# A change to a kernel

A Trainium2 kernel in raw Bass. Each change is traced through the code before it is run; then its result is given, and at the end why.

## The inputs

From the reference program:

~~~python
kernel_name = 'mk_conv_preact_d4_conv_nchw16_e4bbe3'
~~~

The reference program's inputs, by name, type and shape:

~~~text
x: float32 [16, 16, 256, 256]
L0_conv_weight: float32 [16, 16, 3, 3]
L1_conv_W1: float32 [4, 1, 3, 3]
L1_conv_b1: float32 [4]
L1_conv_Wred: float32 [1, 4, 1, 1]
L1_conv_bred: float32 [1]
L1_conv_Wspan: float32 [9, 1, 1, 1]
L1_conv_bspan: float32 [9]
L1_conv_W2: float32 [16, 64, 3, 3]
L1_conv_b2: float32 [16]
L1_conv_Weca: float32 [3]
L2_conv_w: float32 [16]
L2_conv_b: float32 [1]
~~~

## The kernel

This version passes the check below. Parts that the changes do not touch are left out, as marked.

~~~python
from contextlib import ExitStack
import concourse.bass as bass
from concourse import mybir
IMAGES, CHANNELS, SIDE = 16, 16, 256
FEATURES = 4
BLOCK = 8
BLOCKS = SIDE // BLOCK
HALF = BLOCKS // 2
PAD = SIDE + 2
PIXELS = SIDE * SIDE
PAIRS = BLOCKS // 2
P = 128
GROUPS = 4
ROW_N = CHANNELS * PAD
EULER = 2.718281828459045
XSLOTS = 2
WINDOW = 6
WINDOWS = 21
RING = 16
UNITS = 16
TAPS = 6
def window_pairs(s):
    if s == 0:
        return [(slot, slot) for slot in range(4)]
    if s == WINDOWS - 1:
        return [(slot, 3 * s + 1 + slot) for slot in range(4)]
    return [(slot, 3 * s + slot) for slot in range(1, 4)]
def last_window(u):
    return min((4 * u + 4) // 3, WINDOWS - 1)
def pass_table():
    table, done, steps = {}, 0, WINDOWS + 1
    ready = [TAPS * sum(last_window(u) + 3 <= s for u in range(UNITS)) for s in range(steps)]
    total, first = ready[-1], next(s for s in range(steps) if ready[s])
    for s in range(steps):
        for part in range(2):
            goal = (total * (2 * (s - first) + part + 1) + 2 * (steps - first) - 1) // (2 * (steps - first))
            upto = max(done, min(ready[s], goal))
            table[s, part] = [(k // TAPS, k % TAPS) for k in range(done, upto)]
# ... lines 39 to 41 left out
PASSES, REST = pass_table()
def build(nc, x, consts, n_scr, out):
    f32 = mybir.dt.float32
    ALU = mybir.AluOpType
    ACT = mybir.ActivationFunctionType
    AX = mybir.AxisListType
    ctx = ExitStack()
    with ctx:
        def sb(name, shape):
            return ctx.enter_context(nc.sbuf_tensor(name, shape, f32))
        def sem(name):
            return ctx.enter_context(nc.semaphore(name))
        xt = sb("xt", [P, XSLOTS * BLOCKS, PAD])
        rt = sb("rt", [P, 3, 2, GROUPS * PAD])
        hs = sb("hs", [P, 2 * BLOCK * PAD])
        near_t = sb("near_t", [P, RING, PAD])
        near_b = sb("near_b", [P, RING + 2, PAD])
        ft = sb("ft", [P, 2, GROUPS, PAD])
        fb = sb("fb", [P, 2, GROUPS, SIDE])
        ti = sb("ti", [P, 2, GROUPS, SIDE])
        qt = sb("qt", [P, 2, GROUPS, SIDE])
# ... lines 63 to 65 left out
        yt = ti[:, :, :, :].rearrange("p a g w -> p (a g w)").rearrange("p (k w) -> p k w", w=512)
        junk = [hs[:, SIDE * k:SIDE * (k + 1)] for k in range(16)]
        junk += [t[:, a, g, :] for t in (qt, fb) for a in range(2) for g in range(GROUPS)]
        ct = sb("ct", [P, 2, 512])
        w0 = sb("w0", [P, 4, P])
        w0s = sb("w0s", [P, 4, P])
        w1 = sb("w1", [P, 3, 32])
        wq = sb("wq", [P, 32])
        wab = sb("wab", [P, 2, 2, 3, 32])
        w2 = sb("w2", [P, 2, TAPS, 32])
# ... lines 76 to 79 left out
        bcol = sb("bcol", [P, 6])
# ... lines 81 to 83 left out
        mvh, gsh, tvh = sb("mvh", [P, 2]), sb("gsh", [P, 4]), sb("tvh", [P, 4])
# ... lines 85 to 112 left out
        psum = ctx.enter_context(nc.psum_tensor("psum", [P, 8, 512], f32))
# ... lines 114 to 116 left out
        x_wrapped = sem("x_wrapped")
# ... lines 118 to 126 left out
        r_loaded = [sem(f"r_{k}_loaded") for k in range(3)]
        f_summed, ft_made, fb_made = sem("f_summed"), sem("ft_made"), sem("fb_made")
        q_summed, q_made = sem("q_summed"), sem("q_made")
        ab_summed, ab_mult, ti_made = sem("ab_summed"), sem("ab_mult"), sem("ti_made")
        nt_loaded = [sem("near_t_even_loaded"), sem("near_t_odd_loaded")]
        nb_loaded = [sem("near_b_even_loaded"), sem("near_b_odd_loaded")]
        c_summed, c_used = sem("c_summed"), sem("c_used")
# ... lines 134 to 140 left out
        swap_summed, coef3_ready, out_stored = sem("swap_summed"), sem("coef3_ready"), sem("out_stored")
        out_made = [sem("out_top_made"), sem("out_bottom_made")]
        MADE = 6
        HALO_DMAS, OUT_DMAS, R_DMAS = 9, 8, 8
        def need(eng, on, value):
            if value > 0:
                eng.wait_ge(on, value)
        def landed(bottom, w):
            dmas = 0
            for v in range(w % 2, w + 1, 2):
                dmas += len(window_pairs(v % WINDOWS)) + (bottom and v % WINDOWS == 0)
            return 16 * dmas
        LANDED = [[landed(bottom, w) for w in range(IMAGES * WINDOWS)] for bottom in (False, True)]
        def blocks(img, b, n):
            at = (img % XSLOTS) * BLOCKS + b
            return xt[:, at:at + n, 1:SIDE + 1]
# ... lines 157 to 165 left out
        def _(sp):
# ... lines 167 to 172 left out
            def load_x(n, k):
                need(sp, x_loaded[k % 2], (n * (PAIRS // 2) + k // 2) * 32)
                for b in (2 * k, 2 * k + 1):
                    src = x[n:n + 1, :, b * BLOCK:(b + 1) * BLOCK, :]
                    sp.dma_start(xt[:, (n % XSLOTS) * BLOCKS + b, 1:SIDE + 1],
                                 bass.AP(src.tensor, src.offset, [[SIDE, BLOCK], [PIXELS, CHANNELS], [1, SIDE]])
                                 ).then_inc(x_loaded[k % 2], 16)
            def load_halo(n, half):
                b0 = (n % XSLOTS) * BLOCKS + half * HALF
                wrap = (n % XSLOTS) * BLOCKS + (1 - half) * (BLOCKS - 1)
                for dx in range(3):
                    up, down = 32 * dx, 32 * dx + 16
                    last, first, cols = xt[112:128, :, :], xt[0:16, :, :], slice(dx, dx + SIDE)
                    if half == 0:
                        parts = [(up, 1, last, b0, HALF - 1), (up, 0, last, wrap, 1), (down, 0, first, b0 + 1, HALF)]
                    else:
                        parts = [(up, 0, last, b0 - 1, HALF), (down, 0, first, b0 + 1, HALF - 1), (down, HALF - 1, first, wrap, 1)]
                    for at, b, rows, src, n_blocks in parts:
                        sp.dma_start(halo[half][at:at + 16, b:b + n_blocks, :],
                                     rows[:, src:src + n_blocks, cols]).then_inc(halo_loaded[half], 16)
            def near_top(i, s):
                w = i * WINDOWS + s
                sp.wait_ge(ti_made, w + 1)
                for slot, pair in window_pairs(s):
                    need(sp, c_summed, i * UNITS + ((pair - RING) // 4 + 1 if pair >= RING else 0))
                    sp.dma_start(near_t[:, pair % RING, 1:SIDE + 1], ti[slot::4, w % 2, :, :]).then_inc(nt_loaded[w % 2], 16)
            def phase_a(i, n):
                for s in range(WINDOWS + 1):
                    if s > 0:
                        near_top(i, s - 1)
                    if n is not None:
                        if s == 1:
                            need(sp, out_stored, i * OUT_DMAS * 16)
                        if 1 <= s <= PAIRS:
                            load_x(n, s - 1)
                        if s == PAIRS + 2:
                            sp.wait_ge(x_wrapped, (n + 1) * 2)
                            load_halo(n, 0)
                if n is not None:
                    sp.wait_ge(f_summed, (i + 1) * WINDOWS * 2)
                    load_halo(n, 1)
            def phase_b(t, n):
                if n is not None:
                    for k in range(4):
                        sp.wait_ge(n_made, n * 6 + (2, 4, 5, 6)[k])
                        sp.dma_start(n_scr[8 * BLOCK * k + 1:8 * BLOCK * (k + 1) + 1, :]
                                     .rearrange("(b r) (c w) -> (r c) b w", r=BLOCK, c=CHANNELS),
                                     n_stage[:, k % 2, 0:8, :]).then_inc(n_stored[k % 2], 16)
                if t is not None:
                    for half in range(2):
                        sp.wait_ge(out_made[half], (t + 1) * HALF)
                    for r in range(BLOCK):
                        at = (t % XSLOTS) * BLOCKS
                        sp.dma_start(out[t:t + 1, :, r:SIDE:BLOCK, :].rearrange("a c b w -> (a c) b w"),
                                     xt[16 * r:16 * r + 16, at:at + BLOCKS, 1:SIDE + 1]).then_inc(out_stored, 16)
# ... lines 228 to 238 left out
        def _(pool):
# ... lines 240 to 245 left out
            def rstd(img, k, src):
                pool.wait_ge(var_ready[k], img + 1)
                nc.gpsimd.tensor_tensor(rs[k][:, :], src[:, 2:4], expo[:, :], ALU.pow).then_inc(rstd_ready[k], 1)
            def load_r(i, s):
                w = i * WINDOWS + s
                need(pool, f_summed, 2 * (w - 2))
                for half in range(2):
                    for g in range(GROUPS):
                        src = n_scr[half * (SIDE // 2) + WINDOW * s:half * (SIDE // 2) + WINDOW * s + 10, g * GROUPS * PAD:]
                        pool.dma_start(rt[32 * g:32 * g + 30, w % 3, half, 0:GROUPS * PAD - 2],
                                       bass.AP(src.tensor, src.offset, [[ROW_N, 10], [1, 3], [1, GROUPS * PAD - 2]])
                                       ).then_inc(r_loaded[w % 3], 16)
            def near_bottom(i, s):
                w = i * WINDOWS + s
                pool.wait_ge(fb_made, 2 * w + 2)
                for slot, pair in window_pairs(s):
                    need(pool, c_summed, i * UNITS + ((pair - RING) // 4 + 1 if pair >= RING else 0))
                    kept = {0: [RING], 1: [1, RING + 1]}.get(pair, [pair % RING])
                    for at in kept:
                        pool.dma_start(near_b[:, at, 1:SIDE + 1], fb[slot::4, w % 2, :, :]).then_inc(nb_loaded[w % 2], 16)
            def phase_a(i, n):
                for half in range(2):
                    pool.wait_ge(n_stored[half], (i + 1) * 32)
                load_r(i, 0)
                load_r(i, 1)
                for s in range(WINDOWS + 1):
                    if s + 2 < WINDOWS:
                        load_r(i, s + 2)
                    if s > 0:
                        near_bottom(i, s - 1)
                    if n is not None and s == WINDOWS - 1:
                        rstd(n, 0, tvh)
            def phase_b(t, n):
                if t is not None:
                    pool.wait_ge(glog_ready, t + 1)
                    nc.gpsimd.tensor_tensor(gexp[:, :], euler[:, :], glog[:, :], ALU.pow).then_inc(gexp_ready, 1)
                    rstd(t, 2, tvt)
                if n is not None:
                    rstd(n, 1, tvh)
                if t is not None:
                    nc.gpsimd.memset(acc[:, :], 0.0).then_inc(acc_added, 1)
                    for k in range(PAIRS):
                        pool.wait_ge(acc_added, t * (PAIRS + 1) + k + 1)
                        pool.wait_ge(y_added, t * PAIRS + k + 1)
                        nc.gpsimd.tensor_tensor(acc[:, :].rearrange("p (b w) -> p b w", w=SIDE), acc[:, :].rearrange("p (b w) -> p b w", w=SIDE),
                                                blocks(t, 2 * k, 2), ALU.add).then_inc(acc_added, 1)
                    rstd(t, 3, tvt)
# ... lines 293 to 295 left out
        def _(pe):
            pe.wait_ge(consts_in, 144)
            pe.wait_ge(const_made, MADE)
            def group_stats(img, k, small, mv, mats):
                pe.wait_ge(stat_ready[k], img + 1)
                for m, mat in enumerate(mats):
                    last = nc.tensor.matmul(small[:, 2 * m:2 * m + 2], avg[:, mat, :], mv[:, :], start=True, stop=True)
                last.then_inc(group_ready[k], 1)
            def conv1(i, s, turn):
                w = i * WINDOWS + s
                if turn == 0:
                    pe.wait_ge(r_loaded[w % 3], (w // 3 + 1) * R_DMAS * 16)
                need(pe, ft_made, 2 * w + turn)
                need(pe, fb_made, 2 * w + turn)
                for half in range(2):
                    kind = 0 if half == 0 else 1 if s < WINDOWS - 1 else 2
                    for g in range(GROUPS):
                        for a in range(2):
                            row = 32 * (2 * turn + a)
                            last = nc.tensor.matmul(psum[32 * g:32 * g + 32, a, SIDE * half:SIDE * (half + 1)], w1[row:row + 30, kind, :],
                                                    rt[row:row + 30, w % 3, half, g * PAD:g * PAD + SIDE], start=True, stop=True)
                last.then_inc(f_summed, 1)
            def reduce(i, s):
                w = i * WINDOWS + s
                pe.wait_ge(fb_made, 2 * w + 2)
                need(pe, ti_made, w)
                for c in range(GROUPS):
                    for g in range(GROUPS):
                        last = nc.tensor.matmul(psum[32 * c:32 * c + 32, 4 + g, 0:SIDE], wq[32 * g:32 * g + 32, :],
                                                fb[32 * g:32 * g + 32, w % 2, c, :], start=True, stop=True)
                last.then_inc(q_summed, 1)
            def spans(i, s):
                w = i * WINDOWS + s
                pe.wait_ge(ft_made, 2 * w + 2)
                pe.wait_ge(q_made, w + 1)
                for k in range(2):
                    for dx in range(3):
                        for c in range(GROUPS):
                            for g in range(GROUPS):
                                last = nc.tensor.matmul(psum[32 * c:32 * c + 32, 4 + g, SIDE * k:SIDE * (k + 1)],
                                                        wab[32 * g:32 * g + 32, int(s == WINDOWS - 1), k, dx, :],
                                                        ft[32 * g:32 * g + 32, w % 2, c, dx:dx + SIDE], start=(dx == 0), stop=(dx == 2))
                last.then_inc(ab_summed, 1)
            def conv2(i, u, k):
                bank = psum[:, 2 + u % 2, :]
                if k == 0:
                    w = i * WINDOWS + last_window(u)
                    for v in (w - 1, w):
                        need(pe, nt_loaded[v % 2], LANDED[0][v])
                        need(pe, nb_loaded[v % 2], LANDED[1][v])
                    need(pe, c_used, i * UNITS + u - 1)
                for s in range(4):
                    ring, kind, v = ((near_t, 0, 2 * u + s) if s < 2 else (near_b, 1, 2 * u + s - 2))
                    tap = (k + 3 * kind) % TAPS
                    e, dx = tap // 3, tap % 3
                    rows = 32 * s
                    at = (2 * v + e + kind) % RING
                    if kind == 1 and v == 31:
                        step = 17 if e else 1
                        last = nc.tensor.matmul(bank[rows:rows + 32, :], w2[:, kind, tap, :], ring[:, at:at + step + 1:step, dx:dx + SIDE],
                                                start=(k == 0), stop=(k == TAPS - 1))
                    elif at + 1 < RING:
                        last = nc.tensor.matmul(bank[rows:rows + 32, :], w2[:, kind, tap, :], ring[:, at:at + 2, dx:dx + SIDE],
                                                start=(k == 0), stop=(k == TAPS - 1))
                    else:
                        for j, slot in enumerate((at, 0)):
                            last = nc.tensor.matmul(bank[rows:rows + 32, SIDE * j:SIDE * (j + 1)], w2[:, kind, tap, :],
                                                    ring[:, slot, dx:dx + SIDE], start=False, stop=(k == TAPS - 1 and j == 1))
                if u == UNITS - 1 and k == TAPS - 2:
                    for d in range(3):
                        nc.tensor.matmul(bank[32:64, SIDE:2 * SIDE], w2[:, 1, 3 + d, :], near_b[:, RING, d:d + SIDE], start=False, stop=False)
                        nc.tensor.matmul(bank[96:128, SIDE:2 * SIDE], w2[:, 0, d, :], near_t[:, 0, d:d + SIDE], start=False, stop=False)
                if k == TAPS - 1:
                    last.then_inc(c_summed, 1)
# ... lines 370 to 372 left out
            def head_bias(n):
                if n is not None:
                    pe.wait_ge(w0_ready, (n + 1) * 4)
                    for k in range(3):
                        nc.tensor.matmul(small_h[:, 8:9], w0s[:, k, :], gsh[:, 0:1], start=(k == 0), stop=False)
                    nc.tensor.matmul(small_h[:, 8:9], w0s[0:96, 3, :], gsh[0:96, 2:3], start=False, stop=True).then_inc(bias0_ready, 1)
            def tail_logit(t):
                pe.wait_ge(ti_made, (t + 1) * WINDOWS)
                pe.wait_ge(pool_ready, t + 1)
                nc.tensor.matmul(small_t[:, 0:1], avg[:, 4, :], pooled[:, 0:1], start=True, stop=True).then_inc(logit_ready, 1)
            def tail_bias(t):
                pe.wait_ge(wl_ready, (t + 1) * 2)
                nc.tensor.matmul(small_t[:, 4:5], wl[:, :], ab[:, 1:2], start=True, stop=True).then_inc(bias2_ready, 1)
            def phase_a(i, n):
                if i > 0:
                    pe.wait_ge(vs_made, i)
                    pe.wait_ge(y_used, i * PAIRS)
                for s in range(WINDOWS + 1):
                    if s < WINDOWS:
                        conv1(i, s, 0)
                    if s > 0:
                        spans(i, s - 1)
                    if s < WINDOWS:
                        conv1(i, s, 1)
                    for u, k in PASSES[s, 0]:
                        conv2(i, u, k)
                    if s < WINDOWS:
                        reduce(i, s)
                    for u, k in PASSES[s, 1]:
                        conv2(i, u, k)
                    if s == WINDOWS - 1:
                        pe.wait_ge(ft_made, (i + 1) * WINDOWS * 2)
                        head_groups(n)
                head_bias(n)
# ... lines 407 to 460 left out
        def _(act):
# ... lines 462 to 464 left out
            def features(i, s, turn):
                w = i * WINDOWS + s
                act.wait_ge(f_summed, 2 * w + turn + 1)
                if turn == 0:
                    need(act, ab_summed, w - 1)
                    need(act, q_summed, w - 1)
                    if w >= 2:
                        act.wait_ge(nb_loaded[w % 2], LANDED[1][w - 2])
                nc.scalar.activation(ft[:, w % 2, 2 * turn:2 * turn + 2, 1:SIDE + 1], psum[:, 0:2, 0:SIDE],
                                     ACT.Mish, bias=bcol[:, 3:4]).then_inc(ft_made, 1)
                col = 4 if s < WINDOWS - 1 else 5
                nc.scalar.activation(fb[:, w % 2, 2 * turn:2 * turn + 2, :], psum[:, 0:2, SIDE:2 * SIDE],
                                     ACT.Mish, bias=bcol[:, col:col + 1]).then_inc(fb_made, 1)
            def reduced(i, s):
                w = i * WINDOWS + s
                act.wait_ge(q_summed, w + 1)
                need(act, ti_made, w - 1)
                nc.scalar.activation(qt[:, w % 2, :, :], psum[:, 4:8, 0:SIDE], ACT.Relu, bias=bcol[:, 0:1]).then_inc(q_made, 1)
            def output(i, u):
                act.wait_ge(c_summed, i * UNITS + u + 1)
                nc.scalar.activation(ct[:, u % 2, :], psum[:, 2 + u % 2, :], ACT.Mish, bias=bcol[:, 2:3],
                                     accum_out=msum[:, u:u + 1]).then_inc(c_used, 1)
            def outputs(i, passes):
                for u, k in passes:
                    if k == TAPS - 1:
                        output(i, u)
# ... lines 491 to 497 left out
            def phase_a(i, n):
                for s in range(WINDOWS + 1):
                    if s < WINDOWS:
                        features(i, s, 0)
                        features(i, s, 1)
                    outputs(i, PASSES[s, 0])
                    if s < WINDOWS:
                        reduced(i, s)
                    outputs(i, PASSES[s, 1])
                    if n is not None and s == PAIRS + 2:
                        wrap(n)
            def phase_b(t, n):
                if t is not None:
                    outputs(t, REST)
                if n is not None:
                    act.wait_ge(n_coef, n + 1)
                    for k in range(4):
                        if k >= 2:
                            act.wait_ge(n_stored[k % 2], n * 32 + 16)
                        else:
                            nc.scalar.activation(n_stage[:, k, 0:8, 0:PAD:PAD - 1], zero[:, 0:16].rearrange("p (b w) -> p b w", w=2),
                                                 ACT.Copy).then_inc(n_made, 1)
                        nc.scalar.activation(n_stage[:, k % 2, 0:8, 1:SIDE + 1], blocks(n, 8 * k, 8),
                                             ACT.Identity, scale=sv_new[:, 2:3], bias=sv_new[:, 3:4]).then_inc(n_made, 1)
                if t is not None:
                    act.wait_ge(coef2_ready, t + 1)
                    for k in range(PAIRS):
                        act.wait_ge(y_summed, t * PAIRS + k + 1)
                        if k >= 4:
                            act.wait_ge(y_added, t * PAIRS + k - 3)
                        nc.scalar.activation(yt[:, k % 4, :], psum[:, 2 + k % 2, :],
                                             ACT.Identity, scale=inv[:, :], bias=binv[:, :]).then_inc(y_used, 1)
                        nc.scalar.activation(blocks(t, 2 * k, 2), blocks(t, 2 * k, 2),
                                             ACT.Identity, scale=ad[:, 0:1], bias=cst[:, :]).then_inc(x2_made, 1)
                    act.wait_ge(coef3_ready, t + 1)
                    for b in range(HALF, BLOCKS):
                        nc.scalar.activation(blocks(t, b, 1), blocks(t, b, 1), ACT.Identity,
                                             scale=osc[:, b:b + 1], bias=obi[:, b:b + 1]).then_inc(out_made[1], 1)
# ... lines 536 to 538 left out
        def _(dve):
            V = nc.vector
# ... lines 541 to 545 left out
            HEAD, TAIL = 0, 1
            def link(side, ins):
                linked[side] += 1
                ins.then_inc(chain[side], 1)
                dve.wait_ge(chain[side], linked[side])
# ... lines 551 to 567 left out
            def inverted(i, s):
                w = i * WINDOWS + s
                dve.wait_ge(q_made, w + 1)
                if w >= 2:
                    dve.wait_ge(nt_loaded[w % 2], LANDED[0][w - 2])
                dve.wait_ge(ab_summed, w + 1)
                V.tensor_tensor(ti[:, w % 2, :, :], psum[:, 4:8, 0:SIDE], qt[:, w % 2, :, :], ALU.mult).then_inc(ab_mult, 1)
                dve.wait_ge(ab_mult, w + 1)
                V.tensor_tensor(ti[:, w % 2, :, :], psum[:, 4:8, SIDE:2 * SIDE], ti[:, w % 2, :, :], ALU.add).then_inc(ti_made, 1)
            def x_moments(n, k):
                dve.wait_ge(x_loaded[k % 2], (n * (PAIRS // 2) + k // 2 + 1) * 32)
                V.bn_stats(bnx[:, k, :], blocks(n, 2 * k, 2)).then_inc(x_stats, 1)
# ... lines 580 to 588 left out
            def head_bias(n):
                dve.wait_ge(bias0_ready, n + 1)
                V.tensor_scalar(nb0[:, :], small_h[:, 8:9], -1.0, None, ALU.mult).then_inc(nb0_ready, 1)
# ... lines 592 to 615 left out
            def phase_a(i, n):
                for s in range(WINDOWS + 1):
                    if s > 0:
                        inverted(i, s - 1)
                    if n is not None:
                        if 3 <= s < 3 + PAIRS:
                            x_moments(n, s - 3)
                        if s == 3 + PAIRS:
                            head_moments(n)
                        if s == WINDOWS - 1:
                            head_weights(n)
                if n is not None:
                    head_bias(n)
# ... lines 629 to 737 left out
    w1 = np.zeros((P, 3, 32), np.float32)
    wq = np.zeros((P, 32), np.float32)
    wab = np.zeros((P, 2, 2, 3, 32), np.float32)
    w2 = np.zeros((P, 2, TAPS, 32), np.float32)
    bcol = np.zeros((P, 6), np.float32)
# ... lines 743 to 755 left out
    def paired(f, l, last):
        slot, par = divmod(l - 1 if last else l + 1, 2)
        return 8 * f + 4 * par + slot
    for g in range(GROUPS):
        at = 32 * g
# ... lines 761 to 816 left out
def kernel(x, L0_conv_weight, L1_conv_W1, L1_conv_b1, L1_conv_Wred, L1_conv_bred, L1_conv_Wspan, L1_conv_bspan,
# ... lines 818 to 826 left out
    x_ap = nc.dram_tensor("x_dram", [IMAGES, CHANNELS, SIDE, SIDE], f32, kind="ExternalInput").ap()
    consts = {}
    for name, a in _weights(*weights).items():
        arrays[name + "_dram"] = a
        consts[name] = nc.dram_tensor(name + "_dram", a.shape, f32, kind="ExternalInput").ap()
    n_scr = nc.dram_tensor("normalised", [SIDE + 2, ROW_N], f32, kind="Internal").ap()
    out = nc.dram_tensor("out_dram", [IMAGES, CHANNELS, SIDE, SIDE], f32, kind="ExternalOutput").ap()
# ... lines 834 to 837 left out
~~~

## The check

Each version is built for the chip and then run in the instruction-level simulator with its race detector on. The run must end, and the outputs must be finite and agree with the reference within bounds. A version can fail by a data race, a semaphore race, a deadlock, NaN or inf, wrong values, a read of memory that it has not written, or a refusal by the build. The simulator fills memory that was never written with NaN and refuses most reads of bytes that still belong to an earlier tile.

## Change 1, to the kernel above

~~~diff
--- before.py
+++ after.py
@@ -16,6 +16,8 @@
 XSLOTS = 2
 WINDOW = 6
 WINDOWS = 21
+STEPS = (WINDOWS + 1) // 2
+PARTS = 4
 RING = 16
 UNITS = 16
 TAPS = 6
@@ -28,14 +30,14 @@
 def last_window(u):
     return min((4 * u + 4) // 3, WINDOWS - 1)
 def pass_table():
-    table, done, steps = {}, 0, WINDOWS + 1
-    ready = [TAPS * sum(last_window(u) + 3 <= s for u in range(UNITS)) for s in range(steps)]
-    total, first = ready[-1], next(s for s in range(steps) if ready[s])
-    for s in range(steps):
-        for part in range(2):
-            goal = (total * (2 * (s - first) + part + 1) + 2 * (steps - first) - 1) // (2 * (steps - first))
-            upto = max(done, min(ready[s], goal))
-            table[s, part] = [(k // TAPS, k % TAPS) for k in range(done, upto)]
+    table, done, steps = {}, 0, STEPS + 1
+    ready = [TAPS * sum(last_window(u) // 2 + 2 <= d for u in range(UNITS)) for d in range(steps)]
+    total, first = ready[-1], next(d for d in range(steps) if ready[d])
+    for d in range(steps):
+        for part in range(PARTS):
+            goal = -(-total * (PARTS * (d - first) + part + 1) // (PARTS * (steps - first)))
+            upto = max(done, min(ready[d], goal))
+            table[d, part] = [(k // TAPS, k % TAPS) for k in range(done, upto)]
             done = upto
     rest = [(k // TAPS, k % TAPS) for k in range(done, UNITS * TAPS)]
     return table, rest
@@ -52,21 +54,20 @@
         def sem(name):
             return ctx.enter_context(nc.semaphore(name))
         xt = sb("xt", [P, XSLOTS * BLOCKS, PAD])
-        rt = sb("rt", [P, 3, 2, GROUPS * PAD])
+        rt = sb("rt", [P, 4, 2, GROUPS * PAD])
         hs = sb("hs", [P, 2 * BLOCK * PAD])
         near_t = sb("near_t", [P, RING, PAD])
         near_b = sb("near_b", [P, RING + 2, PAD])
-        ft = sb("ft", [P, 2, GROUPS, PAD])
-        fb = sb("fb", [P, 2, GROUPS, SIDE])
-        ti = sb("ti", [P, 2, GROUPS, SIDE])
-        qt = sb("qt", [P, 2, GROUPS, SIDE])
+        ft = sb("ft", [P, GROUPS, 2, PAD])
+        fb = sb("fb", [P, GROUPS, 2, SIDE])
+        ti = sb("ti", [P, GROUPS, 2, SIDE])
+        qt = sb("qt", [P, GROUPS, 2, SIDE])
         halo = [hs[0:96, 0:HALF * SIDE].rearrange("p (b w) -> p b w", w=SIDE),
                 rt[0:96, :, :, :].rearrange("p a h w -> p (a h w)")[:, 0:HALF * SIDE].rearrange("p (b w) -> p b w", w=SIDE)]
         n_stage = hs[:, :].rearrange("p (a b w) -> p a b w", a=2, w=PAD)
-        yt = ti[:, :, :, :].rearrange("p a g w -> p (a g w)").rearrange("p (k w) -> p k w", w=512)
+        yt = ti[:, :, :, :].rearrange("p g a w -> p (g a w)").rearrange("p (k w) -> p k w", w=512)
         junk = [hs[:, SIDE * k:SIDE * (k + 1)] for k in range(16)]
-        junk += [t[:, a, g, :] for t in (qt, fb) for a in range(2) for g in range(GROUPS)]
-        ct = sb("ct", [P, 2, 512])
+        junk += [t[:, g, a, :] for t in (qt, fb) for g in range(GROUPS) for a in range(2)]
         w0 = sb("w0", [P, 4, P])
         w0s = sb("w0s", [P, 4, P])
         w1 = sb("w1", [P, 3, 32])
@@ -124,7 +125,7 @@
         l0_summed, l0_used = sem("l0_summed"), sem("l0_used")
         n_coef, n_made = sem("n_coef"), sem("n_made")
         n_stored = [sem("n_stored_even"), sem("n_stored_odd")]
-        r_loaded = [sem(f"r_{k}_loaded") for k in range(3)]
+        r_loaded = [sem(f"r_{k}_loaded") for k in range(2)]
         f_summed, ft_made, fb_made = sem("f_summed"), sem("ft_made"), sem("fb_made")
         q_summed, q_made = sem("q_summed"), sem("q_made")
         ab_summed, ab_mult, ti_made = sem("ab_summed"), sem("ab_mult"), sem("ti_made")
@@ -145,12 +146,17 @@
         def need(eng, on, value):
             if value > 0:
                 eng.wait_ge(on, value)
-        def landed(bottom, w):
+        def windows(d):
+            return range(2 * d, min(2 * d + 2, WINDOWS))
+        def landed(bottom, t):
             dmas = 0
-            for v in range(w % 2, w + 1, 2):
-                dmas += len(window_pairs(v % WINDOWS)) + (bottom and v % WINDOWS == 0)
+            for v in range(t % 2, t + 1, 2):
+                for s in windows(v % STEPS):
+                    dmas += len(window_pairs(s)) + (bottom and s == 0)
             return 16 * dmas
-        LANDED = [[landed(bottom, w) for w in range(IMAGES * WINDOWS)] for bottom in (False, True)]
+        LANDED = [[landed(bottom, t) for t in range(IMAGES * STEPS)] for bottom in (False, True)]
+        def loaded(t):
+            return 16 * R_DMAS * sum(len(windows(v % STEPS)) for v in range(t % 2, t + 1, 2))
         def blocks(img, b, n):
             at = (img % XSLOTS) * BLOCKS + b
             return xt[:, at:at + n, 1:SIDE + 1]
@@ -190,26 +196,27 @@
                     for at, b, rows, src, n_blocks in parts:
                         sp.dma_start(halo[half][at:at + 16, b:b + n_blocks, :],
                                      rows[:, src:src + n_blocks, cols]).then_inc(halo_loaded[half], 16)
-            def near_top(i, s):
-                w = i * WINDOWS + s
-                sp.wait_ge(ti_made, w + 1)
-                for slot, pair in window_pairs(s):
-                    need(sp, c_summed, i * UNITS + ((pair - RING) // 4 + 1 if pair >= RING else 0))
-                    sp.dma_start(near_t[:, pair % RING, 1:SIDE + 1], ti[slot::4, w % 2, :, :]).then_inc(nt_loaded[w % 2], 16)
+            def near_top(i, d):
+                t = i * STEPS + d
+                sp.wait_ge(ti_made, t + 1)
+                for s in windows(d):
+                    for slot, pair in window_pairs(s):
+                        need(sp, c_summed, i * UNITS + ((pair - RING) // 4 + 1 if pair >= RING else 0))
+                        sp.dma_start(near_t[:, pair % RING, 1:SIDE + 1], ti[slot::4, :, s % 2, :]).then_inc(nt_loaded[t % 2], 16)
             def phase_a(i, n):
-                for s in range(WINDOWS + 1):
-                    if s > 0:
-                        near_top(i, s - 1)
-                    if n is not None:
-                        if s == 1:
-                            need(sp, out_stored, i * OUT_DMAS * 16)
-                        if 1 <= s <= PAIRS:
-                            load_x(n, s - 1)
-                        if s == PAIRS + 2:
-                            sp.wait_ge(x_wrapped, (n + 1) * 2)
-                            load_halo(n, 0)
-                if n is not None:
-                    sp.wait_ge(f_summed, (i + 1) * WINDOWS * 2)
+                for d in range(STEPS + 1):
+                    if n is not None and d == 0:
+                        need(sp, out_stored, i * OUT_DMAS * 16)
+                    if n is not None and d < PAIRS // 2:
+                        load_x(n, 2 * d)
+                        load_x(n, 2 * d + 1)
+                    if d > 0:
+                        near_top(i, d - 1)
+                    if n is not None and d == PAIRS // 2 + 1:
+                        sp.wait_ge(x_wrapped, (n + 1) * 2)
+                        load_halo(n, 0)
+                if n is not None:
+                    sp.wait_ge(f_summed, (i + 1) * STEPS * 4)
                     load_halo(n, 1)
             def phase_b(t, n):
                 if n is not None:
@@ -246,35 +253,35 @@
             def rstd(img, k, src):
                 pool.wait_ge(var_ready[k], img + 1)
                 nc.gpsimd.tensor_tensor(rs[k][:, :], src[:, 2:4], expo[:, :], ALU.pow).then_inc(rstd_ready[k], 1)
-            def load_r(i, s):
-                w = i * WINDOWS + s
-                need(pool, f_summed, 2 * (w - 2))
-                for half in range(2):
-                    for g in range(GROUPS):
-                        src = n_scr[half * (SIDE // 2) + WINDOW * s:half * (SIDE // 2) + WINDOW * s + 10, g * GROUPS * PAD:]
-                        pool.dma_start(rt[32 * g:32 * g + 30, w % 3, half, 0:GROUPS * PAD - 2],
-                                       bass.AP(src.tensor, src.offset, [[ROW_N, 10], [1, 3], [1, GROUPS * PAD - 2]])
-                                       ).then_inc(r_loaded[w % 3], 16)
-            def near_bottom(i, s):
-                w = i * WINDOWS + s
-                pool.wait_ge(fb_made, 2 * w + 2)
-                for slot, pair in window_pairs(s):
-                    need(pool, c_summed, i * UNITS + ((pair - RING) // 4 + 1 if pair >= RING else 0))
-                    kept = {0: [RING], 1: [1, RING + 1]}.get(pair, [pair % RING])
-                    for at in kept:
-                        pool.dma_start(near_b[:, at, 1:SIDE + 1], fb[slot::4, w % 2, :, :]).then_inc(nb_loaded[w % 2], 16)
+            def load_r(i, d):
+                t = i * STEPS + d
+                need(pool, f_summed, 4 * (t - 1))
+                for s in windows(d):
+                    for half in range(2):
+                        for g in range(GROUPS):
+                            src = n_scr[half * (SIDE // 2) + WINDOW * s:half * (SIDE // 2) + WINDOW * s + 10, g * GROUPS * PAD:]
+                            pool.dma_start(rt[32 * g:32 * g + 30, 2 * (t % 2) + s % 2, half, 0:GROUPS * PAD - 2],
+                                           bass.AP(src.tensor, src.offset, [[ROW_N, 10], [1, 3], [1, GROUPS * PAD - 2]])
+                                           ).then_inc(r_loaded[t % 2], 16)
+            def near_bottom(i, d):
+                t = i * STEPS + d
+                pool.wait_ge(fb_made, 2 * t + 2)
+                for s in windows(d):
+                    for slot, pair in window_pairs(s):
+                        need(pool, c_summed, i * UNITS + ((pair - RING) // 4 + 1 if pair >= RING else 0))
+                        kept = {0: [RING], 1: [1, RING + 1]}.get(pair, [pair % RING])
+                        for at in kept:
+                            pool.dma_start(near_b[:, at, 1:SIDE + 1], fb[slot::4, :, s % 2, :]).then_inc(nb_loaded[t % 2], 16)
             def phase_a(i, n):
                 for half in range(2):
                     pool.wait_ge(n_stored[half], (i + 1) * 32)
                 load_r(i, 0)
-                load_r(i, 1)
-                for s in range(WINDOWS + 1):
-                    if s + 2 < WINDOWS:
-                        load_r(i, s + 2)
-                    if s > 0:
-                        near_bottom(i, s - 1)
-                    if n is not None and s == WINDOWS - 1:
-                        rstd(n, 0, tvh)
+                for d in range(STEPS):
+                    if d + 1 < STEPS:
+                        load_r(i, d + 1)
+                    near_bottom(i, d)
+                if n is not None:
+                    rstd(n, 0, tvh)
             def phase_b(t, n):
                 if t is not None:
                     pool.wait_ge(glog_ready, t + 1)
@@ -301,48 +308,52 @@
                 for m, mat in enumerate(mats):
                     last = nc.tensor.matmul(small[:, 2 * m:2 * m + 2], avg[:, mat, :], mv[:, :], start=True, stop=True)
                 last.then_inc(group_ready[k], 1)
-            def conv1(i, s, turn):
-                w = i * WINDOWS + s
-                if turn == 0:
-                    pe.wait_ge(r_loaded[w % 3], (w // 3 + 1) * R_DMAS * 16)
-                need(pe, ft_made, 2 * w + turn)
-                need(pe, fb_made, 2 * w + turn)
-                for half in range(2):
-                    kind = 0 if half == 0 else 1 if s < WINDOWS - 1 else 2
-                    for g in range(GROUPS):
-                        for a in range(2):
-                            row = 32 * (2 * turn + a)
-                            last = nc.tensor.matmul(psum[32 * g:32 * g + 32, a, SIDE * half:SIDE * (half + 1)], w1[row:row + 30, kind, :],
-                                                    rt[row:row + 30, w % 3, half, g * PAD:g * PAD + SIDE], start=True, stop=True)
+            def conv1(i, d, half, turn):
+                t = i * STEPS + d
+                if half == 1 and turn == 0:
+                    pe.wait_ge(r_loaded[t % 2], loaded(t))
+                need(pe, ft_made, 2 * t + (turn if half == 0 else 0))
+                need(pe, fb_made, 2 * t + (2 if half == 0 else turn))
+                n = len(windows(d))
+                kind = 0 if half == 0 else n == 1 and 2 or 1
+                for g in range(GROUPS):
+                    for a in range(2):
+                        row = 32 * (2 * turn + a)
+                        last = nc.tensor.matmul(psum[32 * g:32 * g + 32, a, 0:SIDE * n], w1[row:row + 30, kind, :],
+                                                rt[row:row + 30, 2 * (t % 2):2 * (t % 2) + n, half, g * PAD:g * PAD + SIDE], start=True, stop=True)
                 last.then_inc(f_summed, 1)
-            def reduce(i, s):
-                w = i * WINDOWS + s
-                pe.wait_ge(fb_made, 2 * w + 2)
-                need(pe, ti_made, w)
+            def reduce(i, d):
+                t = i * STEPS + d
+                pe.wait_ge(fb_made, 2 * t + 2)
+                need(pe, ti_made, t)
+                n = len(windows(d))
                 for c in range(GROUPS):
                     for g in range(GROUPS):
-                        last = nc.tensor.matmul(psum[32 * c:32 * c + 32, 4 + g, 0:SIDE], wq[32 * g:32 * g + 32, :],
-                                                fb[32 * g:32 * g + 32, w % 2, c, :], start=True, stop=True)
+                        last = nc.tensor.matmul(psum[32 * c:32 * c + 32, 4 + g, 0:SIDE * n], wq[32 * g:32 * g + 32, :],
+                                                fb[32 * g:32 * g + 32, c, 0:n, :], start=True, stop=True)
                 last.then_inc(q_summed, 1)
-            def spans(i, s):
-                w = i * WINDOWS + s
-                pe.wait_ge(ft_made, 2 * w + 2)
-                pe.wait_ge(q_made, w + 1)
-                for k in range(2):
-                    for dx in range(3):
-                        for c in range(GROUPS):
-                            for g in range(GROUPS):
-                                last = nc.tensor.matmul(psum[32 * c:32 * c + 32, 4 + g, SIDE * k:SIDE * (k + 1)],
-                                                        wab[32 * g:32 * g + 32, int(s == WINDOWS - 1), k, dx, :],
-                                                        ft[32 * g:32 * g + 32, w % 2, c, dx:dx + SIDE], start=(dx == 0), stop=(dx == 2))
+            def spans(i, d, part):
+                t = i * STEPS + d
+                if part == 0:
+                    pe.wait_ge(ft_made, 2 * t + 2)
+                    pe.wait_ge(q_made, t + 1)
+                else:
+                    pe.wait_ge(ab_mult, t + 1)
+                n = len(windows(d))
+                for dx in range(3):
+                    for c in range(GROUPS):
+                        for g in range(GROUPS):
+                            last = nc.tensor.matmul(psum[32 * c:32 * c + 32, 4 + g, 0:SIDE * n], wab[32 * g:32 * g + 32, int(n == 1), part, dx, :],
+                                                    ft[32 * g:32 * g + 32, c, 0:n, dx:dx + SIDE], start=(dx == 0), stop=(dx == 2))
                 last.then_inc(ab_summed, 1)
             def conv2(i, u, k):
                 bank = psum[:, 2 + u % 2, :]
                 if k == 0:
-                    w = i * WINDOWS + last_window(u)
-                    for v in (w - 1, w):
-                        need(pe, nt_loaded[v % 2], LANDED[0][v])
-                        need(pe, nb_loaded[v % 2], LANDED[1][v])
+                    t = i * STEPS + last_window(u) // 2
+                    for v in (t - 1, t):
+                        if v >= 0:
+                            pe.wait_ge(nt_loaded[v % 2], LANDED[0][v])
+                            pe.wait_ge(nb_loaded[v % 2], LANDED[1][v])
                     need(pe, c_used, i * UNITS + u - 1)
                 for s in range(4):
                     ring, kind, v = ((near_t, 0, 2 * u + s) if s < 2 else (near_b, 1, 2 * u + s - 2))
@@ -377,31 +388,39 @@
                         nc.tensor.matmul(small_h[:, 8:9], w0s[:, k, :], gsh[:, 0:1], start=(k == 0), stop=False)
                     nc.tensor.matmul(small_h[:, 8:9], w0s[0:96, 3, :], gsh[0:96, 2:3], start=False, stop=True).then_inc(bias0_ready, 1)
             def tail_logit(t):
-                pe.wait_ge(ti_made, (t + 1) * WINDOWS)
+                pe.wait_ge(ti_made, (t + 1) * STEPS)
                 pe.wait_ge(pool_ready, t + 1)
                 nc.tensor.matmul(small_t[:, 0:1], avg[:, 4, :], pooled[:, 0:1], start=True, stop=True).then_inc(logit_ready, 1)
             def tail_bias(t):
                 pe.wait_ge(wl_ready, (t + 1) * 2)
                 nc.tensor.matmul(small_t[:, 4:5], wl[:, :], ab[:, 1:2], start=True, stop=True).then_inc(bias2_ready, 1)
+            def second(i, d, part):
+                for u, k in PASSES[d, part]:
+                    conv2(i, u, k)
             def phase_a(i, n):
                 if i > 0:
                     pe.wait_ge(vs_made, i)
                     pe.wait_ge(y_used, i * PAIRS)
-                for s in range(WINDOWS + 1):
-                    if s < WINDOWS:
-                        conv1(i, s, 0)
-                    if s > 0:
-                        spans(i, s - 1)
-                    if s < WINDOWS:
-                        conv1(i, s, 1)
-                    for u, k in PASSES[s, 0]:
-                        conv2(i, u, k)
-                    if s < WINDOWS:
-                        reduce(i, s)
-                    for u, k in PASSES[s, 1]:
-                        conv2(i, u, k)
-                    if s == WINDOWS - 1:
-                        pe.wait_ge(ft_made, (i + 1) * WINDOWS * 2)
+                for d in range(STEPS + 1):
+                    if d > 0:
+                        spans(i, d - 1, 0)
+                    if d < STEPS:
+                        conv1(i, d, 1, 0)
+                    second(i, d, 0)
+                    if d < STEPS:
+                        conv1(i, d, 1, 1)
+                    second(i, d, 1)
+                    if d > 0:
+                        spans(i, d - 1, 1)
+                    if d < STEPS:
+                        conv1(i, d, 0, 0)
+                    second(i, d, 2)
+                    if d < STEPS:
+                        reduce(i, d)
+                        conv1(i, d, 0, 1)
+                    second(i, d, 3)
+                    if d == STEPS - 1:
+                        pe.wait_ge(ft_made, (i + 1) * STEPS * 2)
                         head_groups(n)
                 head_bias(n)
             def layer0(n, q):
@@ -462,27 +481,34 @@
             act.wait_ge(consts_in, 144)
             act.wait_ge(const_made, MADE)
             nc.scalar.preload_act_table_set("mish")
-            def features(i, s, turn):
-                w = i * WINDOWS + s
-                act.wait_ge(f_summed, 2 * w + turn + 1)
+            def top(i, d, turn):
+                t = i * STEPS + d
+                n = len(windows(d))
+                act.wait_ge(f_summed, 4 * t + turn + 3)
                 if turn == 0:
-                    need(act, ab_summed, w - 1)
-                    need(act, q_summed, w - 1)
-                    if w >= 2:
-                        act.wait_ge(nb_loaded[w % 2], LANDED[1][w - 2])
-                nc.scalar.activation(ft[:, w % 2, 2 * turn:2 * turn + 2, 1:SIDE + 1], psum[:, 0:2, 0:SIDE],
+                    need(act, ab_summed, 2 * t)
+                nc.scalar.activation(ft[:, 2 * turn:2 * turn + 2, 0:n, 1:SIDE + 1],
+                                     psum[:, 0:2, 0:SIDE * n].rearrange("p a (s w) -> p a s w", w=SIDE),
                                      ACT.Mish, bias=bcol[:, 3:4]).then_inc(ft_made, 1)
-                col = 4 if s < WINDOWS - 1 else 5
-                nc.scalar.activation(fb[:, w % 2, 2 * turn:2 * turn + 2, :], psum[:, 0:2, SIDE:2 * SIDE],
-                                     ACT.Mish, bias=bcol[:, col:col + 1]).then_inc(fb_made, 1)
-            def reduced(i, s):
-                w = i * WINDOWS + s
-                act.wait_ge(q_summed, w + 1)
-                need(act, ti_made, w - 1)
-                nc.scalar.activation(qt[:, w % 2, :, :], psum[:, 4:8, 0:SIDE], ACT.Relu, bias=bcol[:, 0:1]).then_inc(q_made, 1)
+            def bottom(i, d, turn):
+                t = i * STEPS + d
+                n = len(windows(d))
+                act.wait_ge(f_summed, 4 * t + turn + 1)
+                if turn == 0 and t > 0:
+                    act.wait_ge(q_summed, t)
+                    act.wait_ge(nb_loaded[(t - 1) % 2], LANDED[1][t - 1])
+                nc.scalar.activation(fb[:, 2 * turn:2 * turn + 2, 0:n, :], psum[:, 0:2, 0:SIDE * n].rearrange("p a (s w) -> p a s w", w=SIDE),
+                                     ACT.Mish, bias=bcol[:, 5 if n == 1 else 4:6 if n == 1 else 5]).then_inc(fb_made, 1)
+            def reduced(i, d):
+                t = i * STEPS + d
+                n = len(windows(d))
+                act.wait_ge(q_summed, t + 1)
+                need(act, ab_mult, t)
+                nc.scalar.activation(qt[:, :, 0:n, :], psum[:, 4:8, 0:SIDE * n].rearrange("p g (s w) -> p g s w", w=SIDE),
+                                     ACT.Relu, bias=bcol[:, 0:1]).then_inc(q_made, 1)
             def output(i, u):
                 act.wait_ge(c_summed, i * UNITS + u + 1)
-                nc.scalar.activation(ct[:, u % 2, :], psum[:, 2 + u % 2, :], ACT.Mish, bias=bcol[:, 2:3],
+                nc.scalar.activation(psum[:, 2 + u % 2, :], psum[:, 2 + u % 2, :], ACT.Mish, bias=bcol[:, 2:3],
                                      accum_out=msum[:, u:u + 1]).then_inc(c_used, 1)
             def outputs(i, passes):
                 for u, k in passes:
@@ -496,15 +522,21 @@
                 nc.scalar.activation(xt[:, b, 0:1], xt[:, b, SIDE:SIDE + 1], ACT.Copy).then_inc(x_wrapped, 1)
                 nc.scalar.activation(xt[:, b, SIDE + 1:SIDE + 2], xt[:, b, 1:2], ACT.Copy).then_inc(x_wrapped, 1)
             def phase_a(i, n):
-                for s in range(WINDOWS + 1):
-                    if s < WINDOWS:
-                        features(i, s, 0)
-                        features(i, s, 1)
-                    outputs(i, PASSES[s, 0])
-                    if s < WINDOWS:
-                        reduced(i, s)
-                    outputs(i, PASSES[s, 1])
-                    if n is not None and s == PAIRS + 2:
+                for d in range(STEPS + 1):
+                    if d < STEPS:
+                        bottom(i, d, 0)
+                    outputs(i, PASSES[d, 0])
+                    if d < STEPS:
+                        bottom(i, d, 1)
+                    outputs(i, PASSES[d, 1])
+                    if d < STEPS:
+                        top(i, d, 0)
+                    outputs(i, PASSES[d, 2])
+                    if d < STEPS:
+                        reduced(i, d)
+                        top(i, d, 1)
+                    outputs(i, PASSES[d, 3])
+                    if n is not None and d == PAIRS // 2 + 1:
                         wrap(n)
             def phase_b(t, n):
                 if t is not None:
@@ -565,15 +597,20 @@
                 link(side, last)
                 V.tensor_scalar(tv[:, 2:2 + sets], tv[:, 0:sets], -1.0, 1e-5, ALU.mult, ALU.add).then_inc(var_ready[k], 1)
                 dve.wait_ge(rstd_ready[k], img + 1)
-            def inverted(i, s):
-                w = i * WINDOWS + s
-                dve.wait_ge(q_made, w + 1)
-                if w >= 2:
-                    dve.wait_ge(nt_loaded[w % 2], LANDED[0][w - 2])
-                dve.wait_ge(ab_summed, w + 1)
-                V.tensor_tensor(ti[:, w % 2, :, :], psum[:, 4:8, 0:SIDE], qt[:, w % 2, :, :], ALU.mult).then_inc(ab_mult, 1)
-                dve.wait_ge(ab_mult, w + 1)
-                V.tensor_tensor(ti[:, w % 2, :, :], psum[:, 4:8, SIDE:2 * SIDE], ti[:, w % 2, :, :], ALU.add).then_inc(ti_made, 1)
+            def inverted(i, d, part):
+                t = i * STEPS + d
+                n = len(windows(d))
+                dst = ti[:, :, 0:n, :]
+                src = psum[:, 4:8, 0:SIDE * n].rearrange("p g (s w) -> p g s w", w=SIDE)
+                dve.wait_ge(ab_summed, 2 * t + part + 1)
+                if part == 0:
+                    dve.wait_ge(q_made, t + 1)
+                    if t > 0:
+                        dve.wait_ge(nt_loaded[(t - 1) % 2], LANDED[0][t - 1])
+                    V.tensor_tensor(dst, src, qt[:, :, 0:n, :], ALU.mult).then_inc(ab_mult, 1)
+                else:
+                    dve.wait_ge(ab_mult, t + 1)
+                    V.tensor_tensor(dst, src, dst, ALU.add).then_inc(ti_made, 1)
             def x_moments(n, k):
                 dve.wait_ge(x_loaded[k % 2], (n * (PAIRS // 2) + k // 2 + 1) * 32)
                 V.bn_stats(bnx[:, k, :], blocks(n, 2 * k, 2)).then_inc(x_stats, 1)
@@ -614,15 +651,16 @@
                 dve.wait_ge(bias2_ready, t + 1)
                 link(TAIL, V.tensor_scalar(nb2[:, :], small_t[:, 4:5], bcol[:, 1:2], None, ALU.add))
             def phase_a(i, n):
-                for s in range(WINDOWS + 1):
-                    if s > 0:
-                        inverted(i, s - 1)
+                for d in range(STEPS + 1):
+                    for part in range(2):
+                        if d > 0:
+                            inverted(i, d - 1, part)
+                        if n is not None and 1 <= d <= PAIRS // 2:
+                            x_moments(n, 2 * (d - 1) + part)
                     if n is not None:
-                        if 3 <= s < 3 + PAIRS:
-                            x_moments(n, s - 3)
-                        if s == 3 + PAIRS:
+                        if d == PAIRS // 2 + 1:
                             head_moments(n)
-                        if s == WINDOWS - 1:
+                        if d == STEPS - 1:
                             head_weights(n)
                 if n is not None:
                     head_bias(n)
~~~

### Trace

1. Hunks in order.
- Constants: `STEPS` = 11, `PARTS` = 4. `pass_table` is rebuilt over 12 double steps of 4 parts.
- Buffers: `rt` gets 4 slots; `ft`, `fb`, `ti`, `qt` become [group, window of the pair]; `yt` and `junk` follow; `ct` goes.
- Semaphores: two `r_loaded`; `LANDED` and `loaded` count per double step t.
- SP: `near_top`, `load_x` (two per step), `load_halo` waits.
- Pool: `load_r`, `near_bottom`, and `rstd` moved after the loop.
- PE: `conv1` by half and turn (banks 0, 1), `reduce` and two-part `spans` (banks 4 to 7), `conv2` waits, new `phase_a` order.
- ACT: `top`, `bottom`, `reduced`; `output` written into banks 2 and 3.
- DVE: `inverted` in two parts, `x_moments`.

2. Space. `rt` grows by 2·1032·4 = 8256 bytes and `ct` frees 4096, so the net growth is 4160. The printed large tensors sum to about 191 KB against about 212,800 usable bytes. The small unseen ones cannot be added, and the growth is small. Nothing here points at a refusal.

3. Operands. `conv1` streams `rt[row:row + 30, 2 * (t % 2):2 * (t % 2) + n, half, ...]`, which is 2·256 = 512 fp32 columns, one whole bank; the Trainium skill's page on PSUM allows exactly that. `output` writes fp32 into PSUM from ScalarE, which that page also allows. `inverted` has one PSUM input and one SBUF input, which is legal.

4. Banks 0 and 1. Does a `conv1` overwrite unread data? PE order is (half 1, turn 0), (1,1), (0,0), (0,1), so `f_summed` runs 4t+1 to 4t+4. `bottom` waits for 4t+turn+1 and `top` for 4t+turn+3, which match. (1,1) waits `fb_made` 2t+1, (0,0) waits `fb_made` 2t+2, (0,1) waits `ft_made` 2t+1, and the next (1,0) waits `ft_made` for the previous tops. Every overwrite follows its reader.

5. Banks 4 to 7. `reduce` waits `ti_made` t, `spans` part 0 waits `q_made` t+1, part 1 waits `ab_mult` t+1, and `inverted` waits `ab_summed` 2t+part+1. The chain alternates writer and reader. `qt` is reused after `need(act, ab_mult, t)`, and `ft` after `need(act, ab_summed, 2 * t)`. Both close.

6. `rt` slots. `load_r` at t waits `f_summed` 4(t-1), so every `conv1` of t-2 has finished. `loaded(t)` adds 128 per window of the same parity: 256 at t = 0, and +128 at d = 10. `conv1(1,0)` waits for that full total. This closes.

7. Single-buffered `fb` and `ti`. `bottom(d, 0)` waits `q_summed` t and `nb_loaded[(t - 1) % 2]` at `LANDED[1][t - 1]`, so `near_bottom(d - 1)` must have landed wholly. `near_bottom` itself waits on `c_summed` for ring reuse. Question: does PE always finish the needed units before it needs `bottom(d, 0)`? PE waits for it in `conv1(i, d, 1, 1)` through `need(pe, fb_made, 2 * t + 1)`, which stands after `second(i, d, 0)` and before `second(i, d, 1)`. The needed units must therefore complete by part (d, 0). The pass table has to be run.

8. Pass table. `last_window(u) // 2 + 2` for u = 0 to 15 is 2, 3, 4, 4, 5, 6, 6, 7, 8, 8, 9, 10, 10, 11, 12, 12. So `ready` for d = 2 to 11 is 6, 12, 24, 30, 42, 48, 60, 66, 78, 84; total 84, first 2, and the goal is ceil(84·n/40) with n = 4(d-2)+part+1. The value of `done` after each part:
- d=2: 3, 5, 6, 6
- d=3: 11, 12, 12, 12
- d=4: 19, 21, 24, 24
- d=5: 28, 30, 30, 30
- d=6: 36, 38, 40, 42
- d=7: 45, 47, 48, 48
- d=8: 53, 55, 57, 59
- d=9: 61, 63, 66, 66
- d=10: 70, 72, 74, 76
- d=11: 78, 80, 82, 84

9. Need of `near_bottom(d)`. Its second window is s = 2d+1, whose last pair is 3s+3 = 6d+6, needing (6d+6-16)//4+1 units.
- d=2: pair 18, 1 unit (6 passes); after (3,0) 11 are done. Closes.
- d=3: pair 24, 3 units (18 passes); after (4,0) 19. Closes by one pass.
- d=4: pair 30, 4 units (24); after (5,0) 28. Closes.
- d=5: pair 36, 6 units (36); after (6,0) exactly 36. Closes.
- d=6: pair 42, 7 units (42); after (7,0) 45. Closes.
- d=7: pair 48, (48-16)//4+1 = 9 units (54); after (8,0) only 53. Short by one.

10. Recheck of d = 7. `windows(7)` is 14, 15, and `window_pairs(15)` gives 46, 47, 48. At (8, 0), n = 4·6+1 = 25, 84·25 = 2100, and -(-2100 // 40) = 53. Passes 48 to 52 are u = 8, k = 0 to 4. The increment of `c_summed` is only on k = `TAPS - 1` = 5, pass 53, and that lies in `PASSES[8, 1]`.

11. The cycle in image 0, t = 8. Pool sits in `near_bottom(0, 7)` at `need(pool, c_summed, 9)` before pair 48's DMA. ACT sits in `bottom(0, 8, 0)` on `nb_loaded[1]` at `LANDED[1][7]`, which counts that DMA. PE sits in `conv1(0, 8, 1, 1)` at `fb_made` 17, which that activation would raise. `conv2(0, 8, 5)`, the ninth `c_summed` increment, is behind it in PE's stream. A wait holds the rest of its stream, and the skill's reorder window only pulls weight loads ahead of matmuls already in flight, so it opens no way out. Could another increment reach 9? Units 0 to 7 give 8, and only u = 8 gives the next. Nothing breaks the cycle.

12. Does something else fail before step 8? `near_top(7)` holds SP at the same count of 9, which blocks `ti` reuse as well. `near_bottom(9)` would repeat the fault: pair 60 needs 12 units or 72 passes, with 70 after (10,0). The layout change keeps the DMA element order: `ti[slot::4, :, s % 2, :]` still yields partition, then group. The `ft` edge columns are set in left-out lines, so they are not judged.

13. `output` in place: `conv2` for u+2 waits `c_used` at u+1, so the bank is free. `load_x` at d = 0 waits for stores already issued. The internals of `head_groups`, `head_weights` and `wrap` are left out, and the verdict does not rest on them.

14. Weighing. Earlier steps order their accesses by the waits quoted. The one certain fault is the three-engine cycle at d = 8 of the first image, met on every schedule because it depends on program order and counts alone. The forecast is that the run stops there, with PE, ACT and Pool waiting on each other.

Verdict before the run: it deadlocks (chance of passing: 3 in 100).

### Result

The version deadlocked.

~~~text
DeadlockException: Deadlock detected!
simulate(): machine quiescent with 44 timeline(s) still parked — deadlock:
  core 0 I-11384: parked on SemWait { wait: SyncWait { sync_type: semaphore, id: 142, ant_name: Some("fb_made"), wait_mode: sem_ge_imm, wait_value: Some(17), wait_reg: None }, receive_overhead_ns: 29 }
  core 0 I-263: parked on SemWait { wait: SyncWait { sync_type: semaphore, id: 147, ant_name: Some("ti_made"), wait_mode: sem_ge_imm, wait_value: Some(8), wait_reg: None }, receive_overhead_ns: 0 }
  core 0 I-3954: parked on SemWait { wait: SyncWait { sync_type: semaphore, id: 152, ant_name: Some("c_summed"), wait_mode: sem_ge_imm, wait_value: Some(9), wait_reg: None }, receive_overhead_ns: 8 }
[cut]
~~~

## Trying a fix

Step 11 named it: PE parks at `fb_made` 17 and Pool at `c_summed` 9; the `ti_made` 8 wait is `near_top`'s. The printed list is cut. A repair must put pass 53 into `PASSES[8, 0]` and cover step 12's repeat at d = 10.

~~~diff
--- before.py
+++ after.py
@@ -37,5 +37,6 @@
         for part in range(PARTS):
             goal = -(-total * (PARTS * (d - first) + part + 1) // (PARTS * (steps - first)))
-            upto = max(done, min(ready[d], goal))
+            owed = TAPS * ((6 * d - RING) // 4 + 1)
+            upto = max(done, min(ready[d], max(goal, owed)))
             table[d, part] = [(k // TAPS, k % TAPS) for k in range(done, upto)]
             done = upto
~~~

`owed` is what `near_bottom(d - 1)` needs: 54 passes at d = 8 and 72 at d = 10, never above `ready[d]`, so `(8, 0)` and `(10, 0)` rise from 53 and 70 while the other steps already meet it. The added passes need no output held behind the blocked `bottom`, since they start no unit. The main risk is a later fault that the deadlock hid, likely in left-out lines; success is more probable. Chance of passing: 80 in 100.

The patched version passed the check.

The run confirms that the raised table lets every image finish; the patched version was not run on a chip. The patch cures the fault and keeps the single buffers. Pass 53 moves out of part (8, 1), and passes 70 and 71 out of (10, 1), which is left empty. The cause's "must put pass 53 into `PASSES[8, 0]`" is too strong: by count, `second(i, d, 1)` ahead of `conv1(i, d, 1, 1)` would also do (not run).

## Why change 1 failed

The rule comes from the code: `bottom(i, d, 0)` needs the whole previous `near_bottom` landed, and PE waits for that activation after only `PASSES[d, 0]`. Every unit that the ring reuse asks for must stand before that wait.

In the passing kernel `fb` alternated by `w % 2` and waited on `LANDED[1][w - 2]`, which gave a window of slack.

These are real semaphore waits, so a chip would hang too (not run).

The trace in hindsight. The forecast was right. Steps 8 to 11 decided it, and they hold.

Step 12 is false at "`near_top(7)` holds SP at the same count of 9": SP stops earlier in that function, at `sp.wait_ge(ti_made, t + 1)`, as I-263 shows.

Step 12's second shortfall, `near_bottom(9)` with 72 needed and 70 done, is right by count but was never reached in the failing run. The patched version has 72 done after part (10, 0), and its pass takes in the later steps and images. No run mended step 8 alone, so the second shortfall rests on the count. Steps 12 and 13 set left-out lines aside without resting on them.

To carry over. When a double buffer becomes single and its refill waits on a ring that later work frees, check the ring's need at each step against the work that frees it, counting only the work that stands before the freeing engine's own wait for that refill.
